# A change to a kernel

A Trainium2 kernel in raw Bass. Each change is traced through the code before it is run; then its result is given, and at the end why.

## The inputs

The reference program's inputs, by name, type and shape:

~~~text
x: float32 [16, 112, 256]
ctx_1024: float32 [16, 375, 256]
mask_SxS_fk0: float32 [112, 112]
mask_1xS2_bf0: bool [1, 375]
L0_xattn_gamma_pt: float32 [256]
L0_xattn_w_fused: float32 [256, 3200]
L0_xattn_w_attn_out: float32 [1024, 256]
L0_xattn_w_ff_out: float32 [1024, 256]
L0_xattn_gamma_ca: float32 [256]
L0_xattn_gamma_ctx: float32 [256]
L0_xattn_w_q: float32 [256, 1024]
L0_xattn_w_kv: float32 [256, 128]
L0_xattn_w_out: float32 [1024, 256]
L0_xattn_w_ff1: float32 [256, 2048]
L0_xattn_w_ff2: float32 [1024, 256]
L1_xattn_sa_Wq: float32 [256, 256]
L1_xattn_sa_Wq_b: float32 [256]
L1_xattn_sa_Wk: float32 [256, 256]
L1_xattn_sa_Wk_b: float32 [256]
L1_xattn_sa_Wv: float32 [256, 256]
L1_xattn_sa_Wv_b: float32 [256]
L1_xattn_sa_A: float32 [256, 256]
L1_xattn_sa_A_b: float32 [256]
L1_xattn_ca_Wq: float32 [256, 256]
L1_xattn_ca_Wq_b: float32 [256]
L1_xattn_ca_Wk: float32 [256, 256]
L1_xattn_ca_Wk_b: float32 [256]
L1_xattn_ca_Wv: float32 [256, 256]
L1_xattn_ca_Wv_b: float32 [256]
L1_xattn_ca_A: float32 [256, 256]
L1_xattn_ca_A_b: float32 [256]
L1_xattn_lin1_W: float32 [256, 1024]
L1_xattn_lin1_b: float32 [1024]
L1_xattn_lin2_W: float32 [1024, 256]
L1_xattn_lin2_b: float32 [256]
L1_xattn_ln1_g: float32 [256]
L1_xattn_ln1_b: float32 [256]
L1_xattn_ln2_g: float32 [256]
L1_xattn_ln2_b: float32 [256]
L1_xattn_ln3_g: float32 [256]
L1_xattn_ln3_b: float32 [256]
L2_xattn_sa_norm_g: float32 [256]
L2_xattn_sa_norm_b: float32 [256]
L2_xattn_sa_normc_g: float32 [256]
L2_xattn_sa_normc_b: float32 [256]
L2_xattn_sa_wq: float32 [256, 1024]
L2_xattn_sa_wkv: float32 [256, 2048]
L2_xattn_sa_wo: float32 [1024, 256]
L2_xattn_sa_bo: float32 [256]
L2_xattn_sa_rel: float32 [32, 16]
L2_xattn_ca_norm_g: float32 [256]
L2_xattn_ca_norm_b: float32 [256]
L2_xattn_ca_normc_g: float32 [256]
L2_xattn_ca_normc_b: float32 [256]
L2_xattn_ca_wq: float32 [256, 1024]
L2_xattn_ca_wkv: float32 [256, 2048]
L2_xattn_ca_wo: float32 [1024, 256]
L2_xattn_ca_bo: float32 [256]
L2_xattn_ca_rel: float32 [32, 16]
L3_xattn_m_norm_w: float32 [256]
L3_xattn_in_proj_w: float32 [256, 1288]
L3_xattn_conv_w: float32 [768, 4]
L3_xattn_conv_b: float32 [768]
L3_xattn_dt_bias: float32 [8]
L3_xattn_A_log: float32 [8]
L3_xattn_D_skip: float32 [8]
L3_xattn_gnorm_w: float32 [512]
L3_xattn_out_proj_w: float32 [512, 256]
L3_xattn_ca_ln_w: float32 [256]
L3_xattn_ca_ln_b: float32 [256]
L3_xattn_Wq: float32 [256, 256]
L3_xattn_Wk: float32 [256, 256]
L3_xattn_Wv: float32 [256, 256]
L3_xattn_Wo: float32 [256, 256]
~~~

## The kernel

This version passes the check below. Parts that the changes do not touch are left out, as marked.

~~~python
import concourse.bass as bass
from concourse import mybir
from contextlib import ExitStack
F32 = mybir.dt.float32
ALU = mybir.AluOpType
ACT = mybir.ActivationFunctionType
AX = mybir.AxisListType
NB, T, D, S2 = 16, 112, 256, 375
PAIR = 2
TURNS = NB // PAIR
TP = PAIR * T
KT = D // 128
CT, CP = 3, S2 // 3
H = 16
G = 4
FF = 1024
NEG = -3.0e38
EPS = 1e-5
class Signal:
    def __init__(self, ctx, nc, name, per_turn):
        self.sem, self.per_turn = ctx.enter_context(nc.semaphore(name)), per_turn
    def prime(self, eng):
        if self.per_turn:
            eng.sem_inc(self.sem, self.per_turn)
# ... lines 25 to 27 left out
    def last(self, k=None):
        return self, (self.per_turn if k is None else k + 1)
    def count(self, turn, k):
        assert 0 <= k < self.per_turn, k
        return turn * self.per_turn + (self.per_turn + k + 1)
    def count_before(self, turn, k=None):
        return turn * self.per_turn + (self.per_turn if k is None else k + 1)
# ... lines 35 to 38 left out
    for raised, count in marks:
# ... lines 40 to 45 left out
class Ring:
# ... lines 47 to 50 left out
        self.full = Signal(ctx, nc, name + "_full", len(jobs))
        self.order = {}
        for _, e in jobs:
# ... lines 54 to 57 left out
    def bank(self, job):
        return self.banks[self.index[job] % len(self.banks)]
    def free(self, turn, job, *more):
        k, same = earlier(self.index[job], len(self.banks), len(self.jobs))
        last, e = self.jobs[k]
        own = self.order[e].index(last)
        return counts(turn, self.emptied[e].this(own) if same else self.emptied[e].last(own), *more)
    def emptier(self, job):
        return self.emptied[self.jobs[self.index[job]][1]]
    def got(self, job):
        return self.emptier(job).this(self.order[self.jobs[self.index[job]][1]].index(job))
    def count_full(self, turn, job):
        return self.full.count(turn, self.index[job])
    def count_emptied(self, turn, job):
        return self.emptier(job).count(turn, self.order[self.jobs[self.index[job]][1]].index(job))
class Steps:
    def __init__(self, ctx, nc, name, per_turn):
        self.raises, self.k, self.turn = Signal(ctx, nc, name, per_turn), 0, None
        self.sem = self.raises.sem
    def start(self, turn):
        self.k, self.turn = 0, turn
    def count(self):
        self.k += 1
        return self.raises.count(self.turn, self.k - 1)
# ... lines 82 to 85 left out
        last = pe.matmul(out, left, right, start=(k == 0), stop=(k == len(pairs) - 1))
    return last
def wide(ap, axis, n):
    ap = ap.unsqueeze(axis)
    shape = list(ap.shape)
    shape[axis] = n
    return ap.to_broadcast(shape)
# ... lines 93 to 102 left out
        self.keys, self.tiles = (T, 1) if grouped else (CP, CT)
# ... lines 104 to 118 left out
class Attention:
    def __init__(self, ctx, nc, layer, phases, banks, P):
        self.phases, self.P = phases, P
# ... lines 122 to 133 left out
        self.neg_max = Signal(ctx, nc, layer + "_neg_max", maxima)
        self.probs = Signal(ctx, nc, layer + "_probs", probs)
        self.values = Signal(ctx, nc, layer + "_values", pv)
        def sb(name, *shape):
            return ctx.enter_context(nc.sbuf_tensor(f"{layer}_{name}", list(shape), F32))
# ... lines 139 to 160 left out
        S, TR, P, p, pT = self.S, self.TR, self.P, self.p, self.pT
# ... lines 162 to 208 left out
        sem, count = self.pT_free(i, m)
# ... lines 210 to 212 left out
    def scalar(self, act, i, ph):
        S, p, nm = self.S, self.p, self.nm
        def exps(k):
# ... lines 216 to 226 left out
            elif ph.by_probs:
                own = p[:, m % PD, 0:S2]
                act.activation(own, own, ACT.Exp, bias=nm[:, ph.col0 + k:ph.col0 + k + 1], scale=-1.0).then_inc(self.probs.sem, 1)
# ... lines 230 to 235 left out
    def vector(self, dve, i, ph, steps):
        S, P, p, nm, rs = self.S, self.P, self.p, self.nm, self.rs
        def maxima(k):
# ... lines 239 to 241 left out
            if ph.grouped:
# ... lines 243 to 245 left out
                dve.tensor_tensor(own, S.bank(m)[:T, 0:G * T].rearrange("p (g t) -> p g t", g=G), ph.bias(r), ALU.add).then_inc(S.emptier(m).sem, 1)
                dve.wait_ge(S.emptier(m).sem, S.count_emptied(i, m))
                dve.tensor_reduce(nm[:, c:c + G], own, AX.X, ALU.max, negate=True).then_inc(self.neg_max.sem, 1)
# ... lines 249 to 253 left out
            else:
                dve.tensor_reduce(nm[:, ph.col0 + k:ph.col0 + k + 1], S.bank(m)[:T, 0:S2], AX.X, ALU.max, negate=True).then_inc(self.neg_max.sem, 1)
        def turned(k):
            self.turned(dve, i, ph, k, lambda out, src: dve.tensor_copy(out, src))
        def outputs(k):
# ... lines 259 to 268 left out
            dve.tensor_tensor(out, got[:, :, 0:ph.dh], wide(rs[:, g % 2, :], 2, ph.dh), ALU.mult).then_inc(P.emptier(job).sem, 1)
# ... lines 270 to 272 left out
def prime(eng, name, rings, signals):
    for r in rings:
        if name == "pe":
            r.full.prime(eng)
        elif name in r.emptied:
            r.emptied[name].prime(eng)
    for s in signals:
        s.prime(eng)
# ... lines 281 to 286 left out
    for n, src in enumerate(sources):
        last = dve.bn_stats(st[:rows, n, :], src)
# ... lines 289 to 292 left out
        last = dve.bn_aggr(mv[:rows, n, :], st[:rows, n, :])
    last.then_inc(raised.sem, 1)
def inverse_roots(pool, steps, rows, n, variance, ve, rstd, eps, halves, raised):
    pool.tensor_tensor(ve[:rows, 0:n], variance, eps[:rows, 0:n], ALU.add).then_inc(steps.sem, 1)
    pool.wait_ge(steps.sem, steps.count())
    pool.tensor_tensor(rstd[:rows, 0:n], ve[:rows, 0:n], halves[:rows, 0:n], ALU.pow).then_inc(raised.sem, 1)
class Weights:
    def __init__(self, ctx, nc, layer, loads):
        self.loads = loads
        self.sems = {n: ctx.enter_context(nc.semaphore(f"{layer}_weights_{n}")) for n in loads}
    def issue(self, eng, part):
        for dst, src in self.loads[part]:
            eng.dma_start(dst, src).then_inc(self.sems[part], 16)
    def count(self, part):
        return 16 * len(self.loads[part])
# ... lines 308 to 316 left out
def columns(wt, t):
    return lambda kt: wt[:, kt, t * 128:(t + 1) * 128]
def project(pe, P, i, name, tiles, right, *more):
    for sem, count in P.free(i, name, *more):
        pe.wait_ge(sem, count)
    for n, left in enumerate(tiles):
        last = product(pe, P.bank(name)[:, n * TP:(n + 1) * TP], [(left(kt), right[:, kt, :]) for kt in range(KT)])
    last.then_inc(P.full.sem, 1)
def turn_tokens(pe, c, P, i, name, src, *more):
    for sem, count in P.free(i, name, *more):
        pe.wait_ge(sem, count)
    for t in range(KT):
        for j in range(PAIR):
            last = pe.transpose(P.bank(name)[:, t * TP + j * T:t * TP + (j + 1) * T], src[:, j, t * 128:(t + 1) * 128], c.ident[:T, :T])
# ... lines 331 to 340 left out
def feed(sp, i_x, i_context, x, cx, xv, cxv, x_come, c_come):
    if i_x is not None:
        sp.dma_start(x[:, :, :], xv[i_x]).then_inc(x_come.sem, 16)
    if i_context is not None:
        for j in range(PAIR):
            sp.dma_start(cx[:, j, :, :], cxv[i_context, j]).then_inc(c_come.sem, 16)
# ... lines 347 to 353 stand in the diff
    DH, HT = 64, H * 64 // 128
    V = cut(c.even, EVEN_L0)
    f_jobs = [f"f{f}" for f in range(8)]
    ctx = ExitStack()
    with ctx:
        def sb(name, *shape):
            return ctx.enter_context(nc.sbuf_tensor("l0_" + name, list(shape), F32))
        def signal(name, n):
# ... lines 362 to 368 stand in the diff
        th, u = sb("th", 128, 2, TP), sb("u", 128, 2, TP)
        OT = sb("OT", 128, PAIR, 8, T)
        cx, cT = sb("cx", CP, PAIR, CT, D), sb("cT", 128, PAIR, KT, S2)
        ckz, cv = sb("ckz", 128, PAIR, 2, S2), sb("cv", CP, PAIR, CT, DH + 1)
        st, mv = sb("st", 128, 6, 6), sb("mv", 128, 3, 6, 2)
        ve, rstd = sb("ve", 128, 6), sb("rstd", 128, 3, 6)
        cos, sin = sb("cos", 128, TP), sb("sin", 128, TP)
        banks = [ctx.enter_context(nc.psum_tensor(f"l0_bank{b}", [128, 512], F32)) for b in range(8)]
        wf, kv = kp(w["w_fused"]), kp(w["w_kv"])
        first = [(cos[:, :], c.rope[0]), (sin[:, :], c.rope[1])]
        for half in range(2):
            first.append((V["wk"][:, :, half * 64:half * 64 + 64], wf[:, :, 1024:1088]))
            for s in range(2):
                a, b = half * 64 + 32 * s, 1024 + 32 * (1 - s)
                first.append((V["wks"][:, :, a:a + 32], wf[:, :, b:b + 32]))
        first += [(V["wv"], wf[:, :, 1088:1152]), (V["wq"], wf[:, :, 0:1024])]
        weights = Weights(ctx, nc, "l0", {
            "first": first,
            "ff": [(V["wff"], wf[:, :, 1152:1152 + 2 * FF])],
# ... lines 388 to 391 left out
        def self_ready(k):
            marks = [q_done.this(k)] if k < H // G else []
            return marks + ([k_done.this(0), P.got(f"v{PAIR - 1}")] if k == 0 else [])
        def cross_ready(k):
            return [P.got(f"cq{k // G}")] if k % G == 0 and k < H else []
        own = Phase("s", True, H, DH, lambda j, h: qT[:, h // 2, j * T:(j + 1) * T], lambda j, h: kz[:, j, h % 2, :],
                    lambda j, h, t: v[:, j, :], self_ready, bias=lambda r: wide(c.causal[:T, :], 1, G))
        cross = Phase("c", False, H, DH, lambda j, h: qT[:, h // 2, j * T:(j + 1) * T], lambda j, h: ckz[:, j, h % 2, :],
# ... lines 400 to 406 stand in the diff
                 + [(f"y{j}", "dve") for j in range(PAIR)]
                 + [(f"{a}{j}", "act") for j in range(PAIR) for a in ("ck", "cv")]
                 + [("yT", "act")] + [(f"cq{t}", "act") for t in range(HT // 2)]
                 + [("c" + f, "dve") for f in f_jobs] + cross.output_jobs()
                 + [(f"cOT{j}{t}", "act") for j in range(PAIR) for t in range(2)]
                 + [(f"z{j}", "dve") for j in range(PAIR)])
        A = Attention(ctx, nc, "l0", [own, cross], banks, P)
        rings = [P, A.S, A.TR]
        x_come, c_come, z_sent = signal("x_come", 16), signal("context_come", 16 * PAIR), signal("z_sent", 16)
# ... lines 416 to 422 stand in the diff
        block = ctx.enter_context(nc.Block())
        @block.sync
        def _(sp):
            def load_context(i):
                for j in range(PAIR):
                    sp.dma_start(cx[:, j, :, :], cxv[i, j]).then_inc(c_come.sem, 16)
# ... lines 429 to 435 stand in the diff
            for part in ("ff", "out", "cross", "cross_out"):
# ... lines 437 to 447 stand in the diff
        def _(pool):
            prime(pool, "pool", [], [rooted, q_done, pool_steps.raises])
            for a in (kz[:, :, :, :], ckz[:, :, :, :]):
                pool.memset(a, 0.0).then_inc(zeroed, 1)
            for a in (v[:, :, DH:], cv[:, :, :, DH:]):
                pool.memset(a, 1.0).then_inc(zeroed, 1)
            pool.wait_ge(zeroed, 4)
            with pool.Fori(0, TURNS) as i:
                pool_steps.start(i)
# ... lines 457 to 465 stand in the diff
                inverse_roots(pool, pool_steps, T, PAIR, mv[:T, 2, 0:PAIR, 1], ve, rstd[:, 2, :], c.eps, c.halves, rooted)
                pool_steps.end()
        def outputs(pe, i, name, j, wo, wff, *more):
            for sem, count in P.free(i, name, *more):
                pe.wait_ge(sem, count)
            product(pe, P.bank(name)[:T, 0:D],
                             [(hid[:, f, j * T:(j + 1) * T], wff[:, f, :]) for f in range(8)]
# ... lines 473 to 481 left out
        def _(pe):
            prime(pe, "pe", rings, [A.values])
            pe.wait_ge(zeroed, 4)
            with pe.Fori(0, TURNS) as i:
                turn_tokens(pe, c, P, i, "xT", xhat, normed.this(0))
                pe.wait_ge(weights.sems["first"], weights.count("first"))
                project(pe, P, i, "k", [columns(V["wk"], 0), columns(V["wks"], 0)], xT, P.got("xT"))
                for j in range(PAIR):
                    for sem, count in P.free(i, f"v{j}"):
# ... lines 491 to 500 stand in the diff
                A.tensor(pe, i, own, c.ident)
                pe.wait_ge(normed.sem, normed.count(i, 1))
                turn_context(pe, c, P, i, cx)
                for j in range(PAIR):
                    for half in range(2):
                        turn_output(pe, i, j, half, f"OT{j}{half}", P.got(f"sO{j}{H // G - 1}"))
                pe.wait_ge(weights.sems["out"], weights.count("out"))
                for j in range(PAIR):
                    outputs(pe, i, f"y{j}", j, V["wao"], V["wfo"], P.got("f7"), P.got(f"OT{j}1"))
                pe.wait_ge(weights.sems["cross"], weights.count("cross"))
                for j in range(PAIR):
                    for sem, count in P.free(i, f"ck{j}", P.got(f"cT{j}{KT - 1}")):
                        pe.wait_ge(sem, count)
                    product(pe, P.bank(f"ck{j}")[:, 0:S2], [(V["wk2"][:, kt, :], cT[:, j, kt, :]) for kt in range(KT)]).then_inc(P.full.sem, 1)
                    for sem, count in P.free(i, f"cv{j}"):
                        pe.wait_ge(sem, count)
                    for n in range(CT):
                        last = product(pe, P.bank(f"cv{j}")[:CP, n * DH:(n + 1) * DH],
                                       [(cT[:, j, kt, n * CP:(n + 1) * CP], V["wv2"][:, kt, :]) for kt in range(KT)])
                    last.then_inc(P.full.sem, 1)
                turn_tokens(pe, c, P, i, "yT", xhat, normed.this(2))
# ... lines 522 to 529 left out
                pe.wait_ge(weights.sems["cross_out"], weights.count("cross_out"))
                for j in range(PAIR):
                    outputs(pe, i, f"z{j}", j, V["wo2"], V["wf2"], P.got("cf7"), P.got(f"cOT{j}1"))
        def tokens_turned(act, i, name, g):
            act.wait_ge(P.full.sem, P.count_full(i, name))
            for t in range(KT):
                last = act.activation(xT[:, t, :], P.bank(name)[:, t * TP:(t + 1) * TP], ACT.Copy, scale=g[:, t:t + 1])
            last.then_inc(P.emptier(name).sem, 1)
        def gates(act, i, pre, n0):
            for f in range(8):
                name = f"{pre}f{f}"
                act.wait_ge(P.full.sem, P.count_full(i, name))
                if n0 + f >= 2:
                    act.wait_ge(P.emptier(f"{'c' if n0 + f - 2 >= 8 else ''}f{(n0 + f - 2) % 8}").sem, P.count_emptied(i, f"{'c' if n0 + f - 2 >= 8 else ''}f{(n0 + f - 2) % 8}"))
                act.activation(th[:, f % 2, :], P.bank(name)[:, TP:2 * TP], ACT.Tanh, scale=0.5).then_inc(tanh_done.sem, 1)
        def output_turned(act, i, name, j, half):
            act.wait_ge(P.full.sem, P.count_full(i, name))
            act.activation(OT[:, j, 4 * half:4 * half + 4, :].rearrange("p a b -> p (a b)"), P.bank(name)[:, 0:4 * T], ACT.Copy).then_inc(P.emptier(name).sem, 1)
        @block.scalar
# ... lines 549 to 567 stand in the diff
                for j in range(PAIR):
                    for t in range(KT):
                        act.wait_ge(P.full.sem, P.count_full(i, f"cT{j}{t}"))
                        act.activation(cT[:, j, t, :], P.bank(f"cT{j}{t}")[:, 0:S2], ACT.Copy, scale=c.column["L0_gamma_ctx"][:, t:t + 1]).then_inc(P.emptier(f"cT{j}{t}").sem, 1)
                for j in range(PAIR):
                    for half in range(2):
                        output_turned(act, i, f"OT{j}{half}", j, half)
                for j in range(PAIR):
                    name = f"ck{j}"
                    act.wait_ge(P.full.sem, P.count_full(i, name))
                    act.activation(ckz[0:64, j, 0, :], P.bank(name)[0:64, 0:S2], ACT.Copy)
                    act.activation(ckz[64:128, j, 1, :], P.bank(name)[64:128, 0:S2], ACT.Copy).then_inc(P.emptier(name).sem, 1)
                    name = f"cv{j}"
                    act.wait_ge(P.full.sem, P.count_full(i, name))
                    act.activation(cv[:, j, :, 0:DH], P.bank(name)[:CP, 0:CT * DH].rearrange("p (c d) -> p c d", c=CT), ACT.Copy).then_inc(P.emptier(name).sem, 1)
                tokens_turned(act, i, "yT", c.column["L0_gamma_ca"])
                for t in range(HT // 2):
                    name = f"cq{t}"
                    act.wait_ge(P.full.sem, P.count_full(i, name))
                    act.activation(qT[:, 2 * t:2 * t + 2, :].rearrange("p a b -> p (a b)"), P.bank(name)[:, 0:2 * TP],
                                                 ACT.Copy, scale=DH ** -0.5).then_inc(P.emptier(name).sem, 1)
# ... lines 589 to 594 left out
        def _(dve):
            def center(out, src, n, kind, rows):
                return dve.tensor_scalar(out, src, mv[:rows, kind, n, 0:1], rstd[:rows, kind, n:n + 1], ALU.subtract, ALU.mult)
            def hidden(i, pre, n0):
                for f in range(8):
                    name = f"{pre}f{f}"
                    bank = P.bank(name)
                    dve.wait_ge(tanh_done.sem, tanh_done.count(i, n0 + f))
# ... lines 603 to 609 stand in the diff
                statistics(dve, dve_steps, A.scratch, [x[:, j, :] for j in range(PAIR)], st, mv[:, 0, :, :], measured)
                dve.wait_ge(rooted.sem, rooted.count(i, 0))
                for j in range(PAIR):
                    last = center(xhat[:, j, :], x[:, j, :], j, 0, T)
                last.then_inc(normed.sem, 1)
                dve.wait_ge(P.full.sem, P.count_full(i, "k"))
                for s, table in enumerate((cos, sin)):
                    last = dve.scalar_tensor_tensor(ktmp[:, s, :], P.bank("k")[:, s * TP:(s + 1) * TP], 1.0, table[:, :], ALU.mult, ALU.mult)
                last.then_inc(P.emptier("k").sem, 1)
                dve.wait_ge(P.emptier("k").sem, P.count_emptied(i, "k"))
                for half in range(2):
                    rows = slice(64 * half, 64 * half + 64)
                    parts = [ktmp[rows, s, :].rearrange("p (j t) -> p j t", j=PAIR) for s in range(2)]
# ... lines 623 to 635 stand in the diff
                statistics(dve, dve_steps, A.scratch, [cx[:, j, n, :] for j, n in rows], st, mv[:, 1, :, :], measured)
                dve.wait_ge(rooted.sem, rooted.count(i, 1))
                for m, (j, n) in enumerate(rows):
                    last = center(cx[:, j, n, :], cx[:, j, n, :], m, 1, CP)
                last.then_inc(normed.sem, 1)
                A.vector(dve, i, own, dve_steps)
                for j in range(PAIR):
                    dve.wait_ge(P.full.sem, P.count_full(i, f"y{j}"))
                    dve.tensor_tensor(y[:, j, :], P.bank(f"y{j}")[:T, 0:D], x[:, j, :], ALU.add).then_inc(P.emptier(f"y{j}").sem, 1)
                dve.wait_ge(P.emptier("y1").sem, P.count_emptied(i, "y1"))
                statistics(dve, dve_steps, A.scratch, [y[:, j, :] for j in range(PAIR)], st, mv[:, 2, :, :], measured)
# ... lines 647 to 649 left out
                last.then_inc(normed.sem, 1)
                hidden(i, "c", 8)
                A.vector(dve, i, cross, dve_steps)
                dve.wait_ge(z_sent.sem, z_sent.count_before(i))
                for j in range(PAIR):
                    dve.wait_ge(P.full.sem, P.count_full(i, f"z{j}"))
                    dve.tensor_tensor(z[:, j, :], P.bank(f"z{j}")[:T, 0:D], y[:, j, :], ALU.add).then_inc(P.emptier(f"z{j}").sem, 1)
# ... lines 657 to 661 left out
def loads_l1(c, w):
    V = cut(c.odd, ODD_L1)
    return [(V[n], kp(w[k])) for n, k in (("sq", "sa_Wq"), ("sk", "sa_Wk"), ("sv", "sa_Wv"), ("sa", "sa_A"), ("cq", "ca_Wq"), ("ck", "ca_Wk"),
                                          ("cv", "ca_Wv"), ("ca", "ca_A"), ("w1", "lin1_W"), ("w2", "lin2_W"))]
def layer1(nc, c, x_in, context, x_out, mask, w, prefetch):
    DH = D // H
    V = cut(c.odd, ODD_L1)
    ctx = ExitStack()
    with ctx:
        def sb(name, *shape):
            return ctx.enter_context(nc.sbuf_tensor("l1_" + name, list(shape), F32))
        def signal(name, n):
            return Signal(ctx, nc, "l1_" + name, n)
        x, s, z = sb("x", T, PAIR, D), sb("s", T, PAIR, D), sb("z", T, PAIR, D)
        xb, x1 = sb("xb", T, PAIR, D), sb("x1", T, PAIR, D)
        xT, OT, kT = sb("xT", 128, KT, TP), sb("OT", 128, KT, TP), sb("kT", 128, KT, TP)
# ... lines 678 to 698 left out
        P = Ring(ctx, nc, "l1_product", banks[5:8],
                 [("xT", "act"), ("k", "act")] + [(f"q{t}", "dve") for t in range(KT)] + [(f"v{j}", "dve") for j in range(PAIR)]
                 + own.output_jobs()
                 + [(f"cT{j}{t}", "act") for j in range(PAIR) for t in range(KT)] + [("OT", "act")]
                 + [(f"ck{j}{t}", "act") for j in range(PAIR) for t in range(KT)]
                 + [(f"y{j}", "dve") for j in range(PAIR)] + [(n, "dve") for n in values]
# ... lines 705 to 707 left out
        A = Attention(ctx, nc, "l1", [own, cross], banks, P)
        rings = [P, A.S, A.TR]
        x_come, c_come, z_sent = signal("x_come", 16), signal("context_come", 16 * PAIR), signal("z_sent", 16)
        measured, rooted, normed = signal("measured", 3), signal("rooted", 3), signal("normed", 3)
        added = signal("added", 3)
        zeroed, mask_made = (ctx.enter_context(nc.semaphore("l1_" + n)) for n in ("zeroed", "mask_made"))
        dve_steps, pool_steps = Steps(ctx, nc, "l1_dve_step", STEPS["l1_dve"]), Steps(ctx, nc, "l1_pool_step", 3)
# ... lines 715 to 717 left out
        def _(sp):
            def send(i):
                sp.wait_ge(normed.sem, normed.count(i, 2))
                sp.dma_start(zv[i], z[:, :, :]).then_inc(z_sent.sem, 16)
# ... lines 722 to 726 left out
                for sem, count in counts(i, P.full.this(P.index["xT"]), added.this(0)):
# ... lines 728 to 733 left out
            sp.wait_ge(z_sent.sem, z_sent.count_of_all())
        @block.gpsimd
        def _(pool):
            prime(pool, "pool", [], [rooted, added, pool_steps.raises])
            pool.memset(headmask[:, :], DH ** -0.5).then_inc(zeroed, 1)
            for a in (v[:, :, :, DH:], cv[:, :, :, :, DH:]):
                pool.memset(a, 1.0).then_inc(zeroed, 1)
            pool.wait_ge(zeroed, 3)
            pool.affine_select(out=headmask[:, :], in_=headmask[:, :], compare_op=ALU.is_ge, fill=0.0, base=0,
                               pattern=[[-DH, HEADS_PER_TILE]], channel_multiplier=1).then_inc(zeroed, 1)
            pool.wait_ge(zeroed, 4)
            pool.affine_select(out=headmask[:, :], in_=headmask[:, :], compare_op=ALU.is_ge, fill=0.0, base=DH - 1,
                               pattern=[[DH, HEADS_PER_TILE]], channel_multiplier=-1).then_inc(zeroed, 1)
            pool.wait_ge(small.sems["rows"], small.count("rows"))
            with pool.Fori(0, TURNS) as i:
                pool_steps.start(i)
                for n, (src, row) in enumerate(((x, "sa_A_b"), (x1, "ca_A_b"), (x1, "lin2_b"))):
                    if n == 0:
                        for sem, count in counts(i, x_come.this(15), normed.last()):
                            pool.wait_ge(sem, count)
                    else:
                        pool.wait_ge(normed.sem, normed.count(i, n - 1))
# ... lines 756 to 903 left out
EVEN_L2 = [("sq", KT, 1024), ("skv", KT, 2048), ("so", 8, D), ("cq", KT, 1024), ("ckv", KT, 2048), ("co", 8, D), ("bias", H, S2)]
RELS = S2 - 1 + T
def loads_l2(c, w):
    V = cut(c.even, EVEN_L2)
# ... lines 908 to 964 left out
def layer2(nc, c, x_in, context, x_out, lines, w, prefetch):
    DH, HT = 64, H * 64 // 128
    V = cut(c.even, EVEN_L2)
    biasC, biasS = V["bias"][:T], c.odd[:T, c.odd.shape[1] - H * T:].rearrange("p (h t) -> p h t", h=H)
    ctx = ExitStack()
    with ctx:
        def sb(name, *shape):
            return ctx.enter_context(nc.sbuf_tensor("l2_" + name, list(shape), F32))
        def signal(name, n):
            return Signal(ctx, nc, "l2_" + name, n)
        x, y, z, xhat = (sb(n, T, PAIR, D) for n in ("x", "y", "z", "xhat"))
        xT, xcT = sb("xT", 128, KT, TP), sb("xcT", 128, KT, TP)
# ... lines 977 to 1004 left out
        P = Ring(ctx, nc, "l2_product", banks[5:8],
                 [("xT", "act")] + [(f"q{t}", "act") for t in range(4)] + [(f"k{t}", "act") for t in range(4)]
                 + [(f"v{j}{half}", "act") for j in range(PAIR) for half in range(2)] + own.output_jobs()
                 + [(f"cT0{t}", "act") for t in range(KT)] + key_jobs(0, low)
                 + [job for j in range(PAIR) for job in [(f"sOT{j}0", "act"), (f"sOT{j}1", "act"), (f"y{j}", "dve")]]
                 + key_jobs(0, high) + value_jobs(0) + [("yT", "act")] + [(f"cq{t}", "act") for t in range(4)]
# ... lines 1011 to 1013 left out
        A = Attention(ctx, nc, "l2", [own] + cross, banks, P)
        rings = [P, A.S, A.TR]
        x_come, c_come, z_sent = signal("x_come", 16), signal("context_come", 16 * PAIR), signal("z_sent", 16)
        NORMS = ("x", "c0", "y", "c1")
        measured, rooted, normed = signal("measured", 4), signal("rooted", 4), signal("normed", 4)
        added = signal("added", 2)
        zeroed = ctx.enter_context(nc.semaphore("l2_zeroed"))
        dve_steps, pool_steps = Steps(ctx, nc, "l2_dve_step", STEPS["l2_dve"]), Steps(ctx, nc, "l2_pool_step", 4)
# ... lines 1022 to 1049 left out
        def _(pool):
# ... lines 1051 to 1054 left out
            with pool.Fori(0, TURNS) as i:
                pool_steps.start(i)
                for n, name in enumerate(NORMS):
# ... lines 1058 to 1060 left out
                    if name[0] != "c":
                        src, row = (x, "sa_bo") if name == "x" else (y, "ca_bo")
# ... lines 1063 to 1138 left out
        def _(act):
            def move(i, name, out, n=512, rows_=128, **kw):
                act.wait_ge(P.full.sem, P.count_full(i, name))
                src = P.bank(name)[:rows_, 0:n]
                if len(out.shape) == 3:
                    src = src.rearrange("p (a b) -> p a b", a=out.shape[1])
                act.activation(out, src, ACT.Copy, **kw).then_inc(P.emptier(name).sem, 1)
            def tokens(i, name, outs):
                act.wait_ge(P.full.sem, P.count_full(i, name))
                for out, g, b in outs:
                    for t in range(KT):
                        last = act.activation(out[:, t, :], P.bank(name)[:, t * TP:(t + 1) * TP], ACT.Identity,
                                              scale=c.column[g][:, t:t + 1], bias=c.column[b][:, t:t + 1])
# ... lines 1152 to 1200 left out
        def _(dve):
# ... lines 1202 to 1213 left out
            def add(i, name, out, to, *more):
# ... lines 1215 to 1246 left out
D_IN, N_STATE, H_M, HD, TAPS = 512, 128, 8, 64, 4
# ... lines 1248 to 1251 left out
def loads_l3(c, w):
    V = cut(c.odd, ODD_L3)
    return [(V[n], kp(w[k])) for n, k in (("in", "in_proj_w"), ("out", "out_proj_w"), ("wq", "Wq"), ("wk", "Wk"), ("wv", "Wv"), ("wo", "Wo"))]
def layer3(nc, c, x_in, context, x_out, pad_mask, w, prefetch):
    V = cut(c.odd, ODD_L3)
    TILES = (D_IN + 2 * N_STATE) // 128
    ctx = ExitStack()
    with ctx:
        free = [0]
        def sb(name, *shape):
            return ctx.enter_context(nc.sbuf_tensor("l3_" + name, list(shape), F32))[tuple([slice(None)] * len(shape))]
# ... lines 1263 to 1270 left out
        def signal(name, n):
            return Signal(ctx, nc, "l3_" + name, n)
        x, h, z, xhat = (sb(n, T, PAIR, D) for n in ("x", "h", "z", "xhat"))
        xT, OT = sb("xT", 128, KT, TP), sb("OT", 128, KT, TP)
        before = room(128, TILES, PAIR, T + TAPS - 1)
# ... lines 1276 to 1302 left out
        P = Ring(ctx, nc, "l3_product", banks[5:8],
                 [("xT", "act")] + [(f"b{n}", "act") for n in range(3)] + [("dt", "dve"), ("z0", "dve"), ("z1", "dve")]
                 + [(f"cT{j}{t}", "act") for j in range(PAIR) for t in range(KT)]
                 + [(f"ck{j}{t}", "dve") for j in range(PAIR) for t in range(KT)]
                 + [(f"cv{j}{n}", "act") for j in range(PAIR) for n in range(2)]
                 + [("xh0", "act"), ("xh1", "act"), ("g", "act")]
# ... lines 1309 to 1311 left out
        A = Attention(ctx, nc, "l3", [cross], banks, P)
        rings = [P, A.S, A.TR]
        x_come, c_come, z_sent = signal("x_come", 16), signal("context_come", 16 * PAIR), signal("z_sent", 16)
        measured, rooted, normed = signal("measured", 3), signal("rooted", 3), signal("normed", 3)
# ... lines 1316 to 1321 left out
        dve_steps, pool_steps = Steps(ctx, nc, "l3_dve_step", STEPS["l3_dve"]), Steps(ctx, nc, "l3_pool_step", 3)
# ... lines 1323 to 1373 left out
        def _(pe):
# ... lines 1375 to 1381 left out
            with pe.Fori(0, TURNS) as i:
                turn_tokens(pe, c, P, i, "xT", xhat, normed.this(0))
                for n in range(3):
                    tiles = [lambda kt, a=D_IN + 128 * (2 * n + m): V["in"][:, kt, a:a + 128] for m in range(2)]
                    project(pe, P, i, f"b{n}", tiles, xT, P.got("xT"))
# ... lines 1387 to 1400 left out
                        product(pe, P.bank(name)[:, 0:S2], [(V["wk"][:, kt, t * 128:(t + 1) * 128], cT[:, j, kt, :]) for kt in range(KT)]).then_inc(P.full.sem, 1)
# ... lines 1402 to 1461 left out
                act.wait_ge(P.full.sem, P.count_full(i, "xT"))
                for t in range(KT):
                    last = act.activation(xT[:, t, :], P.bank("xT")[:, t * TP:(t + 1) * TP], ACT.Copy, scale=c.column["L3_m_norm_w"][:, t:t + 1])
                last.then_inc(P.emptier("xT").sem, 1)
# ... lines 1466 to 1515 left out
        def _(dve):
# ... lines 1517 to 1521 left out
            dve.wait_ge(small.sems["rows"], small.count("rows"))
# ... lines 1523 to 1525 left out
            dve.tensor_scalar(kept_keys, padded, -1.0, 1.0, ALU.mult, ALU.add).then_inc(ready, 1)
            dve.wait_ge(ready, 4)
            dve.tensor_scalar(padded, padded, PAD, None, ALU.mult).then_inc(ready, 1)
            dve.wait_ge(ready, 5)
            dve.wait_ge(made, 8)
            with dve.Fori(0, TURNS) as i:
                dve_steps.start(i)
                dve.wait_ge(x_come.sem, x_come.count(i, 15))
# ... lines 1534 to 1537 left out
                last.then_inc(normed.sem, 1)
                dve.wait_ge(P.full.sem, P.count_full(i, "dt"))
                dve.tensor_tensor(raw, P.bank("dt")[:T, 0:PAIR * H_M].rearrange("p (j h) -> p j h", j=PAIR), wide(row_dt, 1, PAIR), ALU.add).then_inc(P.emptier("dt").sem, 1)
                dve.wait_ge(P.emptier("dt").sem, P.count_emptied(i, "dt"))
                dve.scalar_tensor_tensor(size, raw, -1.0, raw, ALU.mult, ALU.max).then_inc(dt_sized.sem, 1)
                dve.tensor_scalar(bend, raw, 0.0, None, ALU.max)
                for j in range(PAIR):
                    dve.wait_ge(gate_tanh.sem, gate_tanh.count(i, j))
                    dve.scalar_tensor_tensor(gate[:, j, :], gate[:, j, :], 1.0, P.bank(f"z{j}")[:T, 0:D_IN], ALU.add, ALU.mult).then_inc(P.emptier(f"z{j}").sem, 1)
                dve.wait_ge(dt_exp.sem, dt_exp.count(i, 0))
                dve.tensor_scalar(r, e, 2.0, None, ALU.add).then_inc(dve_steps.sem, 1)
# ... lines 1549 to 1551 left out
                dve.tensor_tensor(zz, e, r, ALU.mult).then_inc(dve_steps.sem, 1)
                dve.wait_ge(dve_steps.sem, dve_steps.count())
                dve.tensor_tensor(z2, zz, zz, ALU.mult).then_inc(dve_steps.sem, 1)
                dve.wait_ge(dve_steps.sem, dve_steps.count())
                dve.tensor_scalar(series, z2, 1.0 / 17, None, ALU.mult).then_inc(dve_steps.sem, 1)
                dve.wait_ge(dve_steps.sem, dve_steps.count())
                for k in (15, 13, 11, 9, 7, 5, 3):
                    dve.scalar_tensor_tensor(series, series, 1.0 / k, z2, ALU.add, ALU.mult).then_inc(dve_steps.sem, 1)
                    dve.wait_ge(dve_steps.sem, dve_steps.count())
                dve.scalar_tensor_tensor(series, series, 1.0, zz, ALU.add, ALU.mult).then_inc(dve_steps.sem, 1)
                dve.wait_ge(dve_steps.sem, dve_steps.count())
                dve.scalar_tensor_tensor(dt, series, 2.0, bend, ALU.mult, ALU.add).then_inc(dve_steps.sem, 1)
                dve.wait_ge(dve_steps.sem, dve_steps.count())
                dve.tensor_tensor(series, dt, wide(row_A, 1, PAIR), ALU.mult).then_inc(dt_decay.sem, 1)
                dve.wait_ge(P.emptier("b2").sem, P.count_emptied(i, "b2"))
                for tap in range(TAPS):
                    for t in range(TILES):
                        src = before[:, t, :, tap:tap + T]
# ... lines 1570 to 1577 left out
                for j in range(PAIR):
                    for t in range(KT):
                        name = f"ck{j}{t}"
                        dve.wait_ge(P.full.sem, P.count_full(i, name))
                        dve.tensor_tensor(ckT[:, j, t, :], P.bank(name)[:, 0:S2], kept_keys, ALU.mult).then_inc(P.emptier(name).sem, 1)
                dve.wait_ge(conv_tanh.sem, conv_tanh.count(i, 0))
                dve.scalar_tensor_tensor(conv, th, 1.0, conv, ALU.add, ALU.mult).then_inc(conv_silu.sem, 1)
                for j in range(PAIR):
                    dve.wait_ge(P.emptier(f"xh{j}").sem, P.count_emptied(i, f"xh{j}"))
                    dve.tensor_tensor(dtx[:, j, :].rearrange("p (h d) -> p h d", h=H_M), xs[:, j, :].rearrange("p (h d) -> p h d", h=H_M),
                                      wide(dt[:, j, :], 2, HD), ALU.mult).then_inc(stepped.sem, 1)
                for j in range(PAIR):
                    for half in range(2):
# ... lines 1591 to 1593 left out
                        dve.tensor_tensor_scan(own, P.bank(name)[:T, 0:G * T], unit, 0.0, ALU.mult, ALU.add).then_inc(P.emptier(name).sem, 1)
                dve.wait_ge(P.emptier("g").sem, P.count_emptied(i, "g"))
                dve.wait_ge(P.emptier("dc11").sem, P.count_emptied(i, "dc11"))
                for j in range(PAIR):
                    for half in range(2):
                        own = decays[:, 2 * j + half, :].rearrange("p (g t) -> p g t", g=G)
                        dve.tensor_tensor(own, own, wide(score[:, j, :], 1, G), ALU.mult).then_inc(weighted.sem, 1)
                dve.wait_ge(skipped.sem, skipped.count(i, 0))
                for j in range(PAIR):
                    dve.wait_ge(P.full.sem, P.count_full(i, f"ys{j}"))
                    dve.tensor_tensor(yg[:, j, :], P.bank(f"ys{j}")[:T, 0:D_IN], dxs[:, j, :], ALU.add).then_inc(P.emptier(f"ys{j}").sem, 1)
                dve.wait_ge(P.emptier("ys1").sem, P.count_emptied(i, "ys1"))
# ... lines 1606 to 1613 left out
                last.then_inc(normed.sem, 1)
                for j in range(PAIR):
                    dve.wait_ge(P.full.sem, P.count_full(i, f"h{j}"))
                    dve.tensor_tensor(h[:, j, :], P.bank(f"h{j}")[:T, 0:D], x[:, j, :], ALU.add).then_inc(P.emptier(f"h{j}").sem, 1)
                dve.wait_ge(P.emptier("h1").sem, P.count_emptied(i, "h1"))
                statistics(dve, dve_steps, A.scratch, [h[:, j, :] for j in range(PAIR)], st, mv, measured)
                dve.wait_ge(rooted.sem, rooted.count(i, 2))
                for j in range(PAIR):
                    last = dve.tensor_scalar(xhat[:, j, :], h[:, j, :], mv[:T, j, 0:1], rstd[:T, 2, j:j + 1], ALU.subtract, ALU.mult)
                last.then_inc(normed.sem, 1)
                A.vector(dve, i, cross, dve_steps)
                dve.wait_ge(z_sent.sem, z_sent.count_before(i))
                for j in range(PAIR):
                    dve.wait_ge(P.full.sem, P.count_full(i, f"o{j}"))
                    dve.tensor_tensor(z[:, j, :], P.bank(f"o{j}")[:T, 0:D], h[:, j, :], ALU.add).then_inc(P.emptier(f"o{j}").sem, 1)
# ... lines 1629 to 1634 left out
           ("L3_m_norm_w", 2), ("L3_conv_b", 6), ("L3_gnorm_w", 4), ("L3_ca_ln_w", 2), ("L3_ca_ln_b", 2)]
class Common:
    pass
def build(nc, a, out):
    c = Common()
    ctx = ExitStack()
# ... lines 1641 to 1647 stand in the diff
        columns_come = ctx.enter_context(nc.semaphore("columns_come"))
        table = sb("columns", 128, a["columns"].shape[1])
        c.column, at = {}, 0
        for name, n in COLUMNS:
            c.column[name] = table[:, at:at + n]
            at += n
        with nc.Block() as block:
            @block.sync
            def _(sp):
                sp.dma_start(table[:, :], a["columns"]).then_inc(columns_come, 16)
# ... lines 1658 to 1685 left out
def rope_tables():
    import numpy as np
    DH = 64
    inv = (np.float32(1.0) / np.float32(10000.0) ** (np.arange(0, DH, 2, dtype=np.float32) / np.float32(DH))).astype(np.float32)
    angle = (np.arange(T, dtype=np.float32)[:, None] * inv[None, :]).astype(np.float32).astype(np.float64)
    cos, sin = np.cos(angle).T, np.sin(angle).T
    cos, sin = np.concatenate([cos] * 4), np.concatenate([-sin, sin] * 2)
    return (np.concatenate([cos] * PAIR, 1).astype(np.float32), np.concatenate([sin] * PAIR, 1).astype(np.float32))
def buckets():
# ... lines 1695 to 1697 left out
    for n in range(RELS):
        rel = n - (S2 - 1)
        out[16 * (rel >= 0) + (abs(rel) if abs(rel) < 8 else 7 + sum(abs(rel) >= w for w in wide_from)), n] = 1.0
    return out
def kernel(**inputs):
# ... lines 1703 to 1709 stand in the diff
    inputs = {n: a for n, a in inputs.items() if n.replace("_xattn", "") not in dict(COLUMNS)}
    for name, a in {**inputs, "rope_cos": cos, "rope_sin": sin, "columns": columns, "buckets": buckets()}.items():
        a = np.ascontiguousarray(a)
        if a.dtype == bool:
            a = np.pad(a, ((0, 0), (0, -a.shape[1] % 4))).view(np.int32)
# ... lines 1715 to 1720 left out
~~~

## The check

Each version is built for the chip and then run in the instruction-level simulator with its race detector on. The run must end, and the outputs must be finite and agree with the reference within bounds. A version can fail by a data race, a semaphore race, a deadlock, NaN or inf, wrong values, a read of memory that it has not written, or a refusal by the build. The simulator fills memory that was never written with NaN and refuses most reads of bytes that still belong to an earlier tile.

## Change 1, to the kernel above

~~~diff
--- before.py
+++ after.py
@@ -347,7 +347,7 @@
 def turn_views(x_in, context, x_out):
     xv, zv = (a.rearrange("(i b) t d -> i t b d", b=PAIR) for a in (x_in, x_out))
     return xv, context.rearrange("(i b) (c p) d -> i b p c d", b=PAIR, p=CP), zv
-EVEN_L0 = [("wq", KT, 1024), ("wqs", KT, 1024), ("wk", KT, 128), ("wks", KT, 128), ("wv", KT, 64), ("wff", KT, 2 * FF),
+EVEN_L0 = [("wq", KT, 1024), ("wk", KT, 128), ("wks", KT, 128), ("wv", KT, 64), ("wff", KT, 2 * FF),
            ("wao", 8, D), ("wfo", 8, D), ("wk2", KT, 128), ("wv2", KT, 64), ("wq2", KT, 1024), ("wff1", KT, 2 * FF),
            ("wo2", 8, D), ("wf2", 8, D)]
 def layer0(nc, c, x_in, context, x_out, w, prefetch):
@@ -362,7 +362,7 @@
             return Signal(ctx, nc, "l0_" + name, n)
         x, y, z = sb("x", T, PAIR, D), sb("y", T, PAIR, D), sb("z", T, PAIR, D)
         xhat, xT = sb("xhat", T, PAIR, D), sb("xT", 128, KT, TP)
-        qT, qS = sb("qT", 128, HT, TP), sb("qS", 128, 2, 2 * TP)
+        qT, qraw, qS = sb("qT", 128, HT, TP), sb("qraw", 128, 2, 2 * TP), sb("qS", 128, HT, TP)
         ktmp, kz = sb("ktmp", 128, 2, TP), sb("kz", 128, PAIR, 2, T)
         v = sb("v", T, PAIR, DH + 1)
         hid = sb("hid", 128, 8, TP)
@@ -400,7 +400,7 @@
                       lambda j, h, t: cv[:, j, t, :], cross_ready)
         P = Ring(ctx, nc, "l0_product", banks[5:8],
                  [("xT", "act"), ("k", "dve")] + [(f"v{j}", "act") for j in range(PAIR)]
-                 + [(f"q{t}{s}", "dve") for t in range(HT // 2) for s in "ab"]
+                 + [(f"q{t}", "act") for t in range(HT // 2)]
                  + [(f, "dve") for f in f_jobs] + own.output_jobs()
                  + [(f"cT{j}{t}", "act") for j in range(PAIR) for t in range(KT)]
                  + [(f"OT{j}{t}", "act") for j in range(PAIR) for t in range(2)]
@@ -416,7 +416,8 @@
         measured, rooted, normed = signal("measured", 3), signal("rooted", 3), signal("normed", 3)
         q_done, k_done = signal("q_done", HT // 2), signal("k_done", 1)
         tanh_done = signal("tanh_done", 16)
-        zeroed, swapped = (ctx.enter_context(nc.semaphore("l0_" + n)) for n in ("zeroed", "swapped"))
+        zeroed = ctx.enter_context(nc.semaphore("l0_zeroed"))
+        q_swapped, q_turned = signal("q_swapped", 16 * 4 * (HT // 2)), signal("q_turned", HT // 2)
         dve_steps, pool_steps = Steps(ctx, nc, "l0_dve_step", STEPS["l0_dve"]), Steps(ctx, nc, "l0_pool_step", 3)
         xv, zv = (a.rearrange("(i b) t d -> i t b d", b=PAIR) for a in (x_in, x_out))
         cxv = context.rearrange("(i b) (c p) d -> i b p c d", b=PAIR, p=CP)
@@ -429,7 +430,13 @@
             def send(i):
                 sp.wait_ge(P.emptier(f"z{PAIR - 1}").sem, P.count_emptied(i, f"z{PAIR - 1}"))
                 sp.dma_start(zv[i], z[:, :, :]).then_inc(z_sent.sem, 16)
-            prime(sp, "sp", [], [x_come, c_come, z_sent])
+            def swap_queries(i):
+                for t in range(HT // 2):
+                    sp.wait_ge(P.emptier(f"q{t}").sem, P.count_emptied(i, f"q{t}"))
+                    for n in range(4):
+                        a, b = 32 * n, 32 * (n ^ 1)
+                        sp.dma_start(qS[a:a + 32, 2 * t:2 * t + 2, :].rearrange("p a b -> p (a b)"), qraw[b:b + 32, t % 2, :]).then_inc(q_swapped.sem, 16)
+            prime(sp, "sp", [], [x_come, c_come, z_sent, q_swapped])
             sp.dma_start(x[:, :, :], xv[0]).then_inc(x_come.sem, 16)
             weights.issue(sp, "first")
             load_context(0)
@@ -437,11 +444,13 @@
                 weights.issue(sp, part)
             prefetch(sp)
             with sp.Fori(0, TURNS - 1) as i:
+                swap_queries(i)
                 sp.wait_ge(P.full.sem, P.count_full(i, f"cT{PAIR - 1}{KT - 1}"))
                 load_context(i + 1)
                 sp.wait_ge(P.emptier(f"y{PAIR - 1}").sem, P.count_emptied(i, f"y{PAIR - 1}"))
                 sp.dma_start(x[:, :, :], xv[i + 1]).then_inc(x_come.sem, 16)
                 send(i)
+            swap_queries(TURNS - 1)
             send(TURNS - 1)
             sp.wait_ge(z_sent.sem, z_sent.count_of_all())
         @block.gpsimd
@@ -457,9 +466,9 @@
                 pool.wait_ge(measured.sem, measured.count(i, 0))
                 inverse_roots(pool, pool_steps, T, PAIR, mv[:T, 0, 0:PAIR, 1], ve, rstd[:, 0, :], c.eps, c.halves, rooted)
                 for t in range(HT // 2):
-                    pool.wait_ge(P.emptier(f"q{t}b").sem, P.count_emptied(i, f"q{t}b"))
-                    own_q = qT[:, 2 * t:2 * t + 2, :].rearrange("p a b -> p (a b)")
-                    pool.tensor_tensor(own_q, own_q, qS[:, t % 2, :], ALU.add).then_inc(q_done.sem, 1)
+                    pool.wait_ge(q_turned.sem, q_turned.count(i, t))
+                    own_q = qT[:, 2 * t:2 * t + 2, :]
+                    pool.tensor_tensor(own_q, own_q, qS[:, 2 * t:2 * t + 2, :], ALU.add).then_inc(q_done.sem, 1)
                 pool.wait_ge(measured.sem, measured.count(i, 1))
                 inverse_roots(pool, pool_steps, CP, 6, mv[:CP, 1, :, 1], ve, rstd[:, 1, :], c.eps, c.halves, rooted)
                 pool.wait_ge(measured.sem, measured.count(i, 2))
@@ -491,10 +500,7 @@
                         pe.wait_ge(sem, count)
                     product(pe, P.bank(f"v{j}")[:T, 0:DH], [(xT[:, kt, j * T:(j + 1) * T], V["wv"][:, kt, :]) for kt in range(KT)]).then_inc(P.full.sem, 1)
                 for t in range(HT // 2):
-                    for s, wt in (("a", V["wq"]), ("b", V["wqs"])):
-                        if s == "b" and t == 0:
-                            pe.wait_ge(swapped, 1)
-                        project(pe, P, i, f"q{t}{s}", [columns(wt, 2 * t), columns(wt, 2 * t + 1)], xT)
+                    project(pe, P, i, f"q{t}", [columns(V["wq"], 2 * t), columns(V["wq"], 2 * t + 1)], xT)
                 pe.wait_ge(weights.sems["ff"], weights.count("ff"))
                 for f in range(8):
                     project(pe, P, i, f"f{f}", [columns(V["wff"], f), columns(V["wff"], 8 + f)], xT)
@@ -549,19 +555,22 @@
         def _(act):
             prime(act, "act", rings, [A.probs, tanh_done])
             act.preload_act_table(ACT.Exp)
-            act.wait_ge(weights.sems["first"], weights.count("first"))
             act.wait_ge(zeroed, 4)
-            for kt in range(KT):
-                for s in range(2):
-                    dst = V["wqs"][:, kt, :].rearrange("p (h s c) -> p h s c", s=2, c=32)[:, :, s, :]
-                    src = V["wq"][:, kt, :].rearrange("p (h s c) -> p h s c", s=2, c=32)[:, :, 1 - s, :]
-                    last = act.activation(dst, src, ACT.Copy)
-            last.then_inc(swapped, 1)
             with act.Fori(0, TURNS) as i:
                 tokens_turned(act, i, "xT", c.column["L0_gamma_pt"])
                 for j in range(PAIR):
                     act.wait_ge(P.full.sem, P.count_full(i, f"v{j}"))
                     act.activation(v[:, j, 0:DH], P.bank(f"v{j}")[:T, 0:DH], ACT.Copy).then_inc(P.emptier(f"v{j}").sem, 1)
+                for t in range(HT // 2):
+                    name = f"q{t}"
+                    if t < 2:
+                        act.wait_ge(q_turned.sem, q_turned.count_before(i, t + 2))
+                        act.wait_ge(q_swapped.sem, q_swapped.count_before(i, 64 * (t + 2) + 63))
+                    else:
+                        act.wait_ge(q_turned.sem, q_turned.count(i, t - 2))
+                        act.wait_ge(q_swapped.sem, q_swapped.count(i, 64 * (t - 2) + 63))
+                    act.wait_ge(P.full.sem, P.count_full(i, name))
+                    act.activation(qraw[:, t % 2, :], P.bank(name)[:, 0:2 * TP], ACT.Copy, scale=DH ** -0.5).then_inc(P.emptier(name).sem, 1)
                 gates(act, i, "", 0)
                 A.scalar(act, i, own)
                 act.wait_ge(weights.sems["cross"], weights.count("cross"))
@@ -603,7 +612,7 @@
                     dve.scalar_tensor_tensor(u[:, f % 2, :], th[:, f % 2, :], 1.0, bank[:, TP:2 * TP], ALU.add, ALU.mult).then_inc(dve_steps.sem, 1)
                     dve.wait_ge(dve_steps.sem, dve_steps.count())
                     dve.scalar_tensor_tensor(hid[:, f, :], u[:, f % 2, :], 0.5, bank[:, 0:TP], ALU.mult, ALU.mult).then_inc(P.emptier(name).sem, 1)
-            prime(dve, "dve", rings, [A.neg_max, measured, normed, k_done, dve_steps.raises])
+            prime(dve, "dve", rings, [A.neg_max, measured, normed, k_done, q_turned, dve_steps.raises])
             with dve.Fori(0, TURNS) as i:
                 dve_steps.start(i)
                 dve.wait_ge(x_come.sem, x_come.count(i, 15))
@@ -623,13 +632,11 @@
                     last = dve.tensor_tensor(kz[rows, :, half, :], parts[0], parts[1], ALU.add)
                 last.then_inc(k_done.sem, 1)
                 for t in range(HT // 2):
-                    dve.wait_ge(q_done.sem, q_done.count_before(i, t + 2) if t < 2 else q_done.count(i, t - 2))
-                    for s, table in (("a", cos), ("b", sin)):
-                        name = f"q{t}{s}"
-                        dve.wait_ge(P.full.sem, P.count_full(i, name))
-                        out = (qT[:, 2 * t:2 * t + 2, :] if s == "a" else qS[:, t % 2, :].rearrange("p (a b) -> p a b", a=2))
-                        dve.scalar_tensor_tensor(out, P.bank(name)[:, 0:2 * TP].rearrange("p (a b) -> p a b", a=2), DH ** -0.5,
-                                                               wide(table[:, :], 1, 2), ALU.mult, ALU.mult).then_inc(P.emptier(name).sem, 1)
+                    name, tiles = f"q{t}", slice(2 * t, 2 * t + 2)
+                    dve.wait_ge(P.emptier(name).sem, P.count_emptied(i, name))
+                    dve.tensor_tensor(qT[:, tiles, :], qraw[:, t % 2, :].rearrange("p (a b) -> p a b", a=2), wide(cos[:, :], 1, 2), ALU.mult)
+                    dve.wait_ge(q_swapped.sem, q_swapped.count(i, 64 * t + 63))
+                    dve.tensor_tensor(qS[:, tiles, :], qS[:, tiles, :], wide(sin[:, :], 1, 2), ALU.mult).then_inc(q_turned.sem, 1)
                 hidden(i, "", 0)
                 dve.wait_ge(c_come.sem, c_come.count(i, 16 * PAIR - 1))
                 rows = [(j, n) for j in range(PAIR) for n in range(CT)]
@@ -1641,7 +1648,7 @@
     with ctx:
         def sb(name, *shape):
             return ctx.enter_context(nc.sbuf_tensor(name, list(shape), F32))
-        c.even = sb("weights_of_layers_0_and_2", 128, sum(k * n for _, k, n in EVEN_L0))
+        c.even = sb("weights_of_layers_0_and_2", 128, max(sum(k * n for _, k, n in sizes) for sizes in (EVEN_L0, EVEN_L2)))
         c.ident, c.causal, c.flip, c.halves, c.eps = (sb(n, 128, k) for n, k in (("identity", 128), ("causal", T), ("reversed_identity", T), ("halves", 6), ("eps", 6)))
         c.rope = a["rope_cos"], a["rope_sin"]
         made = ctx.enter_context(nc.semaphore("constants_made"))
@@ -1703,7 +1710,7 @@
     import numpy as np
     import concourse.bacc as bacc
     from concourse.bass_utils import run_bass_kernel_spmd
-    nc = bacc.Bacc("TRN2", target_bir_lowering=False, num_devices=1)
+    nc = bacc.Bacc("TRN2", target_bir_lowering=False, num_devices=1, dynamic_dma_scratch_size=1024)
     arrays, args = {}, {}
     cos, sin = rope_tables()
     columns = np.concatenate([np.asarray(inputs[n.replace("_", "_xattn_", 1)]).reshape(k, 128).T for n, k in COLUMNS], 1)
~~~

### Trace

1. The diff in order.
 - `EVEN_L0`: drops `wqs`.
 - Buffers: adds `qraw` [128,2,448]; grows `qS` from [128,2,448] to [128,8,224].
 - Ring `P`: eight `q{t}{s}` jobs emptied by dve become four `q{t}` jobs emptied by act.
 - Semaphores: `swapped` goes; `q_swapped` (16*4*4 = 256 per turn) and `q_turned` (4 per turn) come.
 - SP: `swap_queries`, a prime of `q_swapped`, calls in the loop and after it.
 - Pool: waits `q_turned`, adds `qS` to `qT`.
 - PE: one projection per `t`.
 - ACT: weight swap and its wait on `weights.sems["first"]` removed; four copies into `qraw` added.
 - DVE: primes `q_turned`; two SBUF products per `t`.
 - `build`: `c.even` is sized by a maximum. `kernel`: `dynamic_dma_scratch_size=1024`.

2. Does the even weight area still hold both layers? New `EVEN_L0`: 2048+256+256+128+4096+2048+2048+256+128+2048+4096+2048+2048 = 21504 floats. `EVEN_L2`: 2048+4096+2048+2048+4096+2048+6000 = 22384. The maximum is 22384; before it was 21504+2048 = 23552. That frees 4672 bytes per partition. `qraw` costs 3584 and `qS` another 3584, so tensors grow by 2496 bytes net. The whole total cannot be formed from the printed lines. The Trainium skill's SBUF page describes a 16 KiB descriptor carveout for software-generated DMA; the new argument evidently asks for a smaller one. The printed DMAs are on SP. Nothing printed shows a refusal.

3. Is the arithmetic of the rotation kept? For n = 0..3, `32 * (n ^ 1)` gives 32, 0, 96, 64, so each 64-row head swaps its halves. The removed weight copies did the same with `1 - s` on 32-column groups. ACT applies `DH ** -0.5` once to `qraw`; DVE multiplies it by `cos` into `qT` and the swapped rows by `sin` into `qS`; Pool adds them. Shapes: `qraw[:, t % 2, :]` viewed as [128,2,224], the table as [128,2,224], `qT` and `qS` slices [128,2,224]. Values agree.

4. Are the operands legal? ACT reads PSUM and writes SBUF. DVE and Pool touch only SBUF, and all inputs start at partition 0. The DMA steps partitions only in dim 0 and flattens two contiguous tiles of 224 to 448. These forms are legal.

5. What went with the removed blocks? ACT's wait on `weights.sems["first"]` guarded `wq` for its copies; PE still waits on that semaphore before `project(... "k" ...)`, hence before `q0`. DVE reads `cos` and `sin` after `P.full` for `k`, which follows that PE wait. `pe.wait_ge(swapped, 1)` guarded only `wqs`, no longer read. DVE's removed `q_done` wait guarded a two-slot `qS`; `qS` now has its own tiles per `t`.

6. Can `qS` of turn 1 be overwritten while Pool still adds turn 0? ACT reaches `q0` of turn 1 only after `A.scalar(act, i, own)`. Its score work depends on PE, and `self_ready` returns `q_done.this(k)` for k < 4, so all four Pool adds have finished. SP then waits for ACT's emptying of `q{t}`. The reuse is ordered.

7. Does anything deadlock? Turn 0, t=0: ACT waits `q_turned.count_before(0, 2)` = 3 and `q_swapped.count_before(0, 191)` = 192; primes are 4 and 256, so both pass. For t=1 the values are 4 and 256, met by the primes. For t=2: `q_turned` 5 and `q_swapped` 256+64 = 320, which need DVE's and SP's t=0 work, which in turn needs only `q0` emptied. SP reaches `swap_queries(0)` after issuing weights; the body of `prefetch` is left out. Seven loop trips plus `swap_queries(TURNS - 1)` cover eight turns. `send(i)` precedes turn i+1's swaps but needs only turn i's `z1`. No cycle appears in the printed lines.

8. Does reaching an intermediate value of `q_swapped` identify which DMAs finished? SP runs:
 `sp.wait_ge(P.emptier(f"q{t}").sem, P.count_emptied(i, f"q{t}"))`
 then four DMAs, each `.then_inc(q_swapped.sem, 16)`. Between the group for t=0 and that for t=1 there is no wait on `q_swapped`; the only gate is ACT's emptying of `q1`.

9. Is that gate tied to group 0's completion some other way? ACT's waits for `q1` in turn 0 are values 4 and 256, already met, plus `P.full` for `q1`. The PE work for `q1` needs only a free bank. So after `q0` is copied, ACT copies `q1` into the other `qraw` slot without any dependence on group 0. SP may therefore issue group 1 while group 0 is in flight: eight DMAs on one semaphore.

10. DVE at t=0 waits `q_swapped.count(0, 63)` = 0*256 + 256 + 64 = 320. The intended 64 increments are four DMAs of 16. With group 1 in flight there are 128 possible increments, and any 64 satisfy the wait; for instance three DMAs of group 0 plus one of group 1, or parts of several. The Trainium skill's DMA page states that completion is not FIFO per issuing engine and that two DMAs in flight sharing a semaphore let a later one fill the count before an earlier one has landed. Queue order on SP does not repair this. A 32-partition slice even has k = 16 engines, each finishing independently.

11. What follows from an early pass? DVE executes `dve.tensor_tensor(qS[:, tiles, :], qS[:, tiles, :], ...)` on tiles 0 and 1 while a group 0 DMA may still be writing one 32-partition block. ACT's t=2 wait for 320 has the same defect: it may overwrite `qraw` slot 0 while a group 0 DMA still reads it. The data hazard is a consequence of the ambiguous wait.

12. Do middle and last trips recover? At t=2, ACT needs 320 and `q_turned` for t=0; group 2 can then be issued beside an unfinished group 1. The wait for 384 has the same ambiguity. At t=3 the target is 512, the whole turn's total; group 0 of the next turn comes far later, so that one is exact. Turns 1 to 7 repeat this.

13. Do older signals share the pattern? `c_come` is waited at 16*PAIR, every increment outstanding; the next context load waits for `cT11`, after the consumers passed. `weights` waits also use complete totals. `q_swapped` alone is waited part-way with further DMAs allowed in flight.

14. Ranking: values, operands and progress close. The wait for 320, reachable by increments of two unordered DMA groups, is present in the first turn as a structural ambiguity. The touched-bytes race on `qS` and `qraw` depends on it and comes second. The forecast is a semaphore race on `q_swapped`.

Verdict before the run: it fails with a semaphore race (chance of passing: 7 in 100).

### Result

The version failed with a semaphore race.

~~~text
SemaphoreRace: DVE (I-1964) waits for semaphore $136 l0_q_swapped >= 320, which can be met by SP (I-168) (incremented it to 272), SP (I-169) (incremented it to 288), SP (I-170) (incremented it to 304), SP (I-171) (incremented it to 320) and also by SP (I-175) (incremented it to 336), SP (I-176) (incremented it to 352), SP (I-177) (incremented it to 368), SP (I-178) (incremented it to 384): on hardware the wait may pass after either.
~~~

## Trying a fix

Step 10 of the trace found this: the DVE's wait for `l0_q_swapped` at 320 is the one for t=0. I-168 to I-171 are group 0's four DMAs, I-175 to I-178 group 1's. While all groups raise one semaphore and the part-way waits stay, each group's issue must follow the previous group's completed count, which one SP wait supplies for every consumer.

~~~diff
--- before.py
+++ after.py
@@ -437,4 +437,5 @@
                         a, b = 32 * n, 32 * (n ^ 1)
                         sp.dma_start(qS[a:a + 32, 2 * t:2 * t + 2, :].rearrange("p a b -> p (a b)"), qraw[b:b + 32, t % 2, :]).then_inc(q_swapped.sem, 16)
+                    sp.wait_ge(q_swapped.sem, q_swapped.count(i, 64 * t + 63))
             prime(sp, "sp", [], [x_come, c_come, z_sent, q_swapped])
             sp.dma_start(x[:, :, :], xv[0]).then_inc(x_come.sem, 16)
~~~

SP issues group t+1 only after all 64 increments of group t, so the DVE's waits and ACT's waits before reusing `qraw` become exact, across turns too. The new wait needs only DMAs already issued, hence adds no cycle. It adds no memory and no semaphore. The remaining risk is a second fault that the first one hid, such as a data race on `qS`, or one that rests on left-out lines, but the printed orders of `qraw`, `qS` and `qT` close. Chance of passing: 88 in 100.

The patched version passed the check.

The pass confirms that the race of step 10 is gone and that the added wait closes no cycle; the patched version was not run on a chip. The patch cures the fault with more order than needed: `swap_queries` now holds each group back until the one before it has landed, so the overlap of groups that the two `qraw` slots allowed is given up. One semaphore for each `qraw` slot would be a looser mend: group t+2 is issued only after ACT's wait for group t and after DVE's `q_turned` for it, so the groups on one semaphore are ordered. That form was not run.

## Why change 1 failed

The rule is the Trainium skill's DMA page's: when DMAs in flight share a semaphore, a later one's early completions can fill an earlier one's count. Before the change no DMA fed `qS`: PE projected the swapped queries through `wqs`, and compute engines' increments counted each step. A chip could be harmed too: DVE could multiply rows of `qS` that have not landed. That chip outcome is not run.

The trace in hindsight. Steps 8, 9 and 10 decided it, and they hold but for one example in step 10. With k = 16 each DMA raises the semaphore once from every engine, and such an increment lands only after that engine's earlier writes. A whole DMA of group 1 therefore cannot be counted while a DMA of group 0 has not landed. What a chip can meet is step 10's other case, parts of several: fast engines' increments from group 1 stand in for a slow engine's from group 0. Recounted: 21504, 22384 and 23552 floats, 2496 bytes net growth, 256 increments a turn, and 512 as the exact last target of turn 0. Step 11's early use of `qS` and reuse of the `qraw` slot stays a consequence that no run showed; the patched version orders both through SP's wait. Step 2's space doubt is settled for the build, since the failing version already reached the simulator. Step 7 rested on the unprinted `prefetch`; the patched version keeps the waits it traced, adds one on SP, and ends.

To carry over. When a change splits a transfer into several groups of DMAs that raise one semaphore, check for each part-way wait whether a later group can be issued before the earlier one has landed; where it can, only the total of the groups that can be in flight together says which DMAs are done.
